# A change to a kernel

A Trainium2 kernel in raw Bass. Each change is traced through the code before it is run; then its result is given, and at the end why.

## The inputs

From the reference program:

~~~python
kernel_name = 'mk_macaron_d2_jaxref_r8_782ae7'
~~~

The reference program's inputs, by name, type and shape:

~~~text
L0_attn_hidden_states: float32 [1, 1024, 256]
L0_attn_Wq: float32 [256, 256]
L0_attn_Wk: float32 [256, 256]
L0_attn_Wv: float32 [256, 256]
L0_attn_Wo: float32 [256, 256]
L0_attn_learnable_bias: float32 [32, 128]
L0_attn_softmax_offset: float32 [32]
L0_ffn_gate_cp: float32 [2033]
L0_ffn_up_cp: float32 [2033]
L0_ffn_down_cp: float32 [2033]
L1_attn_w_q: float32 [256, 2048]
L1_attn_w_kv: float32 [256, 1024]
L1_attn_w_dense: float32 [2048, 256]
L1_ffn_w_gate_up: float32 [2048, 256]
L1_ffn_w_proj: float32 [256, 1024]
~~~

## The kernel

This version passes the check below. Parts that the changes do not touch are left out, as marked.

~~~python
from contextlib import ExitStack
import numpy as np
import concourse.bass as bass
from concourse import mybir
F32 = mybir.dt.float32
F32R = mybir.dt.float32r
BF16 = mybir.dt.bfloat16
F16 = mybir.dt.float16
U8 = mybir.dt.uint8
U32 = mybir.dt.uint32
ALU = mybir.AluOpType
ACT = mybir.ActivationFunctionType
AX_X = mybir.AxisListType.X
P = 128
S = 1024
D = 256
TB = S // P
KT = D // P
HALF = 512
# ... lines 20 to 23 left out
BIG = float(2.0 ** 100)
LOWEST = -3.0e38
H0 = 32
D0 = D // H0
BAND = 128
GH = 4
NG = H0 // GH
ROWS = 96
H1 = 16
GR = 4
DH = 128
# ... lines 35 to 52 left out
def shape_constants():
# ... lines 54 to 72 left out
    btab = np.concatenate([hi, hi, lo], axis=1).transpose(1, 0, 2).reshape(ROWS, 2 * P).copy()
    mask = in_next.T.astype(np.uint8)
# ... lines 75 to 77 left out
    inv = (np.float32(1.0) / np.float32(10000.0) ** (np.arange(half, dtype=np.float32) / np.float32(half))).astype(np.float32)
    fr = np.outer(np.arange(S, dtype=np.float32), inv).astype(np.float32)
    c, s = np.cos(fr.astype(np.float64)), np.sin(fr.astype(np.float64))
    rope = np.zeros((S, 2, 2, D0))
    for w, sc in ((0, D0 ** -0.5), (1, 1.0)):
# ... lines 83 to 99 stand in the diff
    k = row // 16 + row % 4 - 1
    return np.clip(first[None, :] + k[:, None], 0, NCTRL - 1)
def element_bytes(dt):
    return {F32: 4, F32R: 4, BF16: 2, F16: 2, U32: 4}[dt]
def build(nc, a):
    ctx = ExitStack()
    with ctx:
        def sem(name):
            return ctx.enter_context(nc.semaphore(name))
        class Zone:
            def __init__(self, at):
                self.at = at
            def __call__(self, name, shape, dt):
# ... lines 113 to 115 left out
                t = nc.alloc_sbuf_tensor_at(name, shape, dt, offset=self.at)
                self.at += -(-n * element_bytes(dt) // 32) * 32
                return t
        with ExitStack() as named:
            bank = [named.enter_context(nc.psum_tensor(f"bank{i}", [P, HALF], F32))[:, :] for i in range(8)]
        pair = [ctx.enter_context(nc.psum_tensor(f"pair{i}", [P, 2 * HALF], F32)) for i in range(2)]
        keep = Zone(16512)
        X = keep("X", [P, TB, D], F32)
        xn = keep("xn", [P, TB, D], F32)
# ... lines 125 to 136 stand in the diff
        rstd = keep("rstd", [P, TB], F32)
        mhalf = keep("mhalf", [P, TB], F32)
        ones = keep("ones", [P, 2], F32)
        rms_v = keep("rms_v", [P, TB], F32)
        rms_r = keep("rms_r", [P, TB], F32)
        zone_a = keep.at
        za = Zone(zone_a)
        W0 = za("W0", [P, 3, 2, KT * INTER], F32R)
        zone_z = za.at
# ... lines 146 to 184 left out
        assert z.at <= zone_f
        z = Zone(zone_q)
        btab = z("btab", [ROWS, 2 * P], F32)
        btabR = z("btabR", [ROWS, 2 * P], F32R)
# ... lines 189 to 191 left out
        assert z.at <= 229344
        gc = Zone(z.at)("gc", [ROWS, NCHUNK], F32)
        z = Zone(zone_z)
# ... lines 195 to 205 stand in the diff
        DEN = z("DEN", [P, TB, GH], F32)
        REC = z("REC", [P, TB, GH], F32)
        offb = z("offb", [P, H0], F32)
        WOA = z("WOA", [P, 2, KT, D], F32R)
        zone_pt = z.at
        PT = z("PT", [P, 2, GH, S], F32)
        assert z.at <= 229344, z.at
        z = Zone(zone_pt)
        rope = z("rope", [P, TB, 2, 2, D0], F32)
        WA = z("WA", [P, 2, KT, 3 * D], F32R)
        t1 = z("t1", [P, 2, 2, H0, D0], F32)
# ... lines 217 to 225 stand in the diff
        KH1 = z("KH1", [P, 2, GR, S], F16)
        VH1 = z("VH1", [P, 2, TB, GR * DH], F16)
        QH1 = z("QH1", [P, 2, S], F16)
        P1 = z("P1", [P, 2, S], F32)
        PT1 = z("PT1", [P, 3, 2, S], F16)
        C1 = z("C1", [P, 2, DH], F32)
        CT1 = z("CT1", [P, 2, S], F32R)
        mx1 = z("mx1", [P, 2], F32)
        nm1 = z("nm1", [P, 2], F32)
        den1 = z("den1", [P, 2], F32)
# ... lines 236 to 254 stand in the diff
            s[name] = sem(name)
        w0_in = [sem(f"w0_in{i}") for i in range(3)]
        xh_in = [sem(f"xh_in{i}") for i in range(2)]
        strip_s = [sem(f"strip_s{i}") for i in range(2)]
        strip_t = [sem(f"strip_t{i}") for i in range(2)]
# ... lines 260 to 266 left out
        for ib in range(TB):
            j0 = max(0, (ib - 1) * P)
            TILES1.append((ib, 0, j0, (ib + 1) * P - j0))
            for c, j in enumerate(range(0, j0, HALF)):
                TILES1.append((ib, c + 1, j, min(HALF, j0 - j)))
        N1 = len(TILES1)
        def tiles2(jb):
            return [(b, max(b * HALF, jb * P), (b + 1) * HALF - max(b * HALF, jb * P)) for b in range(2) if jb * P < (b + 1) * HALF]
# ... lines 275 to 294 stand in the diff
            return sum(1 for u in TQ[:at_tq[use] + 1] if u[0] != "o")
        def wait_tq_bank(eng, use):
            i = at_tq[use]
            if i:
                kind, g, h = TQ[i - 1]
                if kind == "o":
                    eng.wait_ge(s["on"], 2 * g + h + 1)
                else:
                    eng.wait_ge(s["tq_ev"], count_tq(TQ[i - 1]))
# ... lines 304 to 312 left out
        at_rt = {u: i for i, u in enumerate(RT)}
        def count_rt(use):
            return sum(1 for u in RT[:at_rt[use] + 1] if u[0] == use[0])
        def wait_rt_bank(eng, use):
            i = at_rt[use] - 2
            if i >= 0:
                eng.wait_ge(s["tp_lo"] if RT[i][0] == "t" else s["dn_acc"], count_rt(RT[i]))
        block = ctx.enter_context(nc.Block())
# ... lines 321 to 328 stand in the diff
            for r in range(3):
                sp.dma_start(gtab[SEG_ROWS * r:SEG_ROWS * (r + 1), :], a["c_gtab"][SEG_ROWS * r:SEG_ROWS * (r + 1), :]).then_inc(s["sp_gt"], 16)
            for m in range(3):
                if m == 2:
                    sp.wait_ge(s["sp_gc"], 3)
                for r in range(3):
                    sp.dma_start(cprow[SEG_ROWS * r:SEG_ROWS * (r + 1), m % 2, :], a["cp"][m]).then_inc(w0_in[m], 16)
# ... lines 336 to 369 stand in the diff
                    sp.wait_ge(s["q_ops"], 9 * (c - 2) + 1)
                if c < 4:
                    src = a["w_gu"][4 * P * c:4 * P * (c + 1), :].rearrange("(b p) d -> p b d", p=P)
                    sp.dma_start(q_raw[:, c % 2, :].rearrange("p (b d) -> p b d", b=4), src).then_inc(quant_in[c % 2], 16)
                else:
                    sp.dma_start(q_raw[:, c % 2, :], a["w_pj"][P * (c - 4):P * (c - 3), :]).then_inc(quant_in[c % 2], 16)
            sp.wait_ge(s["x_new"], 3 * TB)
            for c in range(5):
                if c >= 2:
                    sp.wait_ge(s["w1_lo"], c - 1)
                src = [a["w_q"][0:P, :], a["w_q"][P:2 * P, :], a["w_kv"].rearrange("(k p) n -> p k n", p=P),
# ... lines 381 to 393 left out
        def _(pool):
# ... lines 395 to 401 left out
            def squares(g):
                for t in range(2 * MT):
                    pool.wait_ge(s["sq"], 2 * MT * g + t + 1)
                    cols = sqa[:, HALF * (t // MT):HALF * (t // MT + 1)]
                    if t % MT == 0:
                        pool.tensor_scalar(cols, sq[:, t % 2, :], 1.0, 0.0, ALU.mult, ALU.add).then_inc(s["sqa"], 1)
                    else:
                        pool.wait_ge(s["sqa"], 2 * MT * g + t)
                        pool.tensor_tensor(cols, cols, sq[:, t % 2, :], ALU.add).then_inc(s["sqa"], 1)
                pool.wait_ge(s["rms_v"], g + 1)
                pool.tensor_tensor(rms_r[:, :], rms_v[:, :], mhalf[:, :], ALU.pow).then_inc(s["rms_r"], 1)
# ... lines 413 to 428 stand in the diff
                    pool.wait_ge(s["vst"], g - 1)
                pool.tensor_scalar(V32[:, g % 2, :, :, 0:D0], V9[:, :, GH * g:GH * (g + 1), :], 1.0, 0.0, ALU.mult, ALU.add).then_inc(s["vst"], 1)
            norm(2)
# ... lines 432 to 437 left out
        def _(act):
            def copy(out, in_):
                return act.activation(out, in_, ACT.Copy)
# ... lines 441 to 487 left out
            def qkv():
                for tb in range(TB):
                    act.wait_ge(s["v_mm"], tb + 1)
                    copy(V9[:, tb, :, :].rearrange("p h d -> p (h d)"), bank[2 + tb % 2][:, 0:D]).then_inc(s["v9"], 1)
                    act.wait_ge(s["rt2"], tb + 1)
                    copy(QKP[:, tb, :, :, 0:D0], t1[:, tb % 2, :, :, :]).then_inc(s["p_hi"], 1)
                    act.wait_ge(s["p_r1"], tb + 1)
                    copy(QKP[:, tb, :, :, D0:2 * D0], t2[:, tb % 2, :, :, :]).then_inc(s["p_mid"], 1)
            tqb = bank[5].bitcast(BF16)
# ... lines 497 to 534 stand in the diff
                if g:
                    act.wait_ge(s["otr"], 2 * g)
                for b in range(2):
                    copy(oS[:, HALF * b:HALF * (b + 1)], bank[6 + b]).then_inc(s["acc_ev"], 1)
# ... lines 539 to 541 left out
            def quant_out(c):
                act.wait_ge(s["q_tr"], c + 1)
                src = bank[4 + c % 2].bitcast(BF16)
# ... lines 545 to 548 left out
            def grouped():
# ... lines 550 to 553 left out
                def scores(n):
                    ib = n % TB
# ... lines 556 to 560 left out
                    act.activation(P1[:, n % 2, 0:P * (ib + 1)], pair[m % 2][:, 0:P * (ib + 1)], ACT.Exp,
                                   bias=nm1[:, n % 2:n % 2 + 1], scale=SCALE1, accum_out=den1[:, n % 2:n % 2 + 1]).then_inc(s["sc_exp"], 1)
# ... lines 563 to 604 left out
        def _(pe):
            def products(out, lhs, rhs, passes, last_kt=KT, first=True, last=True):
                todo = [(k, l, r) for k in range(last_kt) for l, r in passes]
                for i, (k, l, r) in enumerate(todo):
                    ins = pe.matmul(out, lhs(l, k), rhs(r, k), start=first and i == 0, stop=last and i == len(todo) - 1)
                return ins
# ... lines 611 to 617 stand in the diff
                        pe.wait_ge(s["sp_gc"], 3 * (m + 1))
                    view = gcR[:, m % 2, :].rearrange("p (i k) -> p k i", k=KT if m < 2 else MT)
                    rhs = view[:, c // 2, HALF * (c % 2):HALF * (c % 2 + 1)] if m < 2 else view[:, 2 * c:2 * c + 2, :]
                    if j >= 2:
                        pe.wait_ge(s["sp_wf"], j - 1)
                    pe.matmul(bank[4 + j % 2], btabR[:, 0:P], rhs, start=True, stop=True).then_inc(s["sp_a"], 1)
                    if j >= 2:
                        pe.wait_ge(s["sp_pred"], j - 1)
                    pe.matmul(bank[6 + j % 2], btabR[:, P:2 * P], rhs, start=True, stop=True).then_inc(s["sp_b"], 1)
            def transposed(i, ready, per_half):
                for th in range(2):
                    pe.wait_ge(ready, per_half[th])
                    for hh in range(2):
                        for b in range(4):
                            ins = pe.transpose(bank[2 * th + hh][:, P * b:P * (b + 1)], xn[:, 4 * th + b, P * hh:P * (hh + 1)], ident)
# ... lines 633 to 636 left out
            def ffn(f):
# ... lines 638 to 652 left out
                def down(t):
# ... lines 654 to 656 left out
                    for hh in range(2):
                        for i, (l, p) in enumerate(passes):
                            w = W0[:, 2, l, D * k + P * hh:D * k + P * (hh + 1)] if f < 2 else WD1[:, k, P * hh:P * (hh + 1)]
                            ins = pe.matmul(bank[2 * tc + hh], w, (hH if p == 0 else hL)[:, r, :],
                                            start=(k == 0 and i == 0), stop=(k == MT - 1 and i == len(passes) - 1))
                    ins.then_inc(s["down"], 1)
                def back(tc):
                    pe.wait_ge(s["ot"], 4 * f + 2 * tc + 2)
                    for b in range(2):
                        for q in range(2):
                            for hh in range(2):
                                tb = 2 * b + q
                                ins = pe.transpose(bank[2 * tc + b][:, D * q + P * hh:D * q + P * (hh + 1)],
# ... lines 670 to 681 left out
                if g >= 0:
                    pe.wait_ge(s["sqa"], 2 * MT * (g + 1))
                    pe.wait_ge(s["silu"], base + 2 * MT)
                    for tb in range(TB):
                        ins = pe.matmul(bank[4][:, tb:tb + 1], sqa[:, P * tb:P * (tb + 1)], ones[:, 0:1], start=True, stop=True)
# ... lines 687 to 697 left out
                    products(bank[2 + tb % 2][:, 0:D], lambda p, k: ln(p, k, P * tb, P), lambda p, k: WA[:, p, k, 2 * D:3 * D], PASSES3).then_inc(s["v_mm"], 1)
            tqb = bank[5].bitcast(BF16)
            def stack(use):
# ... lines 701 to 736 stand in the diff
                    pe.wait_ge(s["vst"], g + 1)
                    if g:
                        pe.wait_ge(s["acc_ev"], 2 * g)
                for b, i0, ni in tiles2(jb):
                    for h in range(GH):
                        o = i0 - jb * P
                        ins = pe.matmul(bank[6 + b][32 * h:32 * (h + 1), i0 - HALF * b:i0 - HALF * b + ni], V32[:, g % 2, jb, h, :],
                                        PT[:, jb % 2, h, o:o + ni], start=(jb == 0), stop=True, skip_group_check=True)
                ins.then_inc(s["pv"], 1)
            def outputs(g, w):
                pe.wait_ge(s["acc_ev"], 2 * g + w + 1)
                wait_tq_bank(pe, ("o", g, w))
                for b in range(4):
                    ins = pe.transpose(bank[5][:, P * b:P * (b + 1)], oS[:, HALF * w + P * b:HALF * w + P * (b + 1)], ident)
                ins.then_inc(s["otr"], 1)
            def attention():
# ... lines 753 to 785 stand in the diff
            def attention_out():
                transposed(2, s["on"], (2 * NG, 2 * NG))
                pe.wait_ge(s["ln_lo"], 4 * 2 + 4)
                for tb in range(TB):
                    ins = products(bank[4 + tb // 2][:, D * (tb % 2):D * (tb % 2 + 1)], lambda p, k: ln(p, k, P * tb, P),
                                   lambda p, k: WOA[:, p, k, :], PASSES3)
                    if tb % 2:
                        ins.then_inc(s["wo_mm"], 1)
            def quant_turn():
                for c in range(6):
# ... lines 796 to 799 left out
                    for b in range(8):
                        src = q_keep[:, c, D * (b % 4) + P * (b // 4):D * (b % 4) + P * (b // 4 + 1)] if c < 4 else q_keep[:, c, P * b:P * (b + 1)]
                        ins = pe.transpose(dst[:, P * b:P * (b + 1)], src, identb[:, :])
                    ins.then_inc(s["q_tr"], 1)
            def grouped():
                pe.wait_ge(s["ln_lo"], 4 * TR_OF_SUB[4] + 4)
                pe.wait_ge(s["w1_lo"], 5)
                for t in range(16):
                    if t >= 4:
                        pe.wait_ge(s["k_lo"], t - 3)
                    if t < 8:
                        ins = products(bank[t % 4], lambda p, k: WKV1[:, p, k, DH * (t // 2):DH * (t // 2 + 1)],
                                       lambda p, k: ln(p, k, HALF * (t % 2), HALF), PASSES3)
                    else:
                        ins = products(bank[t % 4], lambda p, k: ln(p, k, P * (t - 8), P),
# ... lines 815 to 824 left out
                def scores(n):
                    h, ib = n // TB, n % TB
# ... lines 827 to 830 left out
                    for c in range(1 if ib < 4 else 2):
                        nj = min(HALF, P * (ib + 1) - HALF * c)
                        out = pair[m % 2][:, HALF * c:HALF * c + nj]
                        for i, (l, r) in enumerate(PASSES3):
                            ins = pe.matmul(out, QH1[:, l, P * ib:P * (ib + 1)], KH1[:, r, h // (H1 // GR), HALF * c:HALF * c + nj],
                                            start=(i == 0), stop=(i == 2))
                    ins = pe.matmul(pair[m % 2][:, P * ib:P * (ib + 1)], identb[:, :], causalb[:, :], start=False, stop=True, skip_group_check=True)
# ... lines 838 to 845 left out
                for n in range(-1, STEPS + 5):
# ... lines 847 to 856 left out
                    if 1 <= n <= STEPS:
                        m = n - 1
                        pe.wait_ge(s["sc_exp"], m + 1)
                        for c in range(1 if m % TB < 4 else 2):
                            use = ("t", m, c)
                            wait_rt_bank(pe, use)
                            for b in range(min(4, m % TB + 1 - 4 * c)):
                                ins = pe.transpose(bank[4 + at_rt[use] % 2][:, P * b:P * (b + 1)], P1[:, m % 2, HALF * c + P * b:HALF * c + P * (b + 1)], ident)
                            ins.then_inc(s["tp"], 1)
                    if 3 <= n <= STEPS + 2:
# ... lines 867 to 872 left out
                        for jb in range(nb):
                            for i, (l, r) in enumerate(PASSES3):
                                ins = pe.matmul(bank[6][:, 0:DH], PT1[:, m % 3, l, P * jb:P * (jb + 1)], VH1[:, r, jb, DH * grp:DH * (grp + 1)],
# ... lines 876 to 887 left out
                for b in range(4):
                    for q in range(2):
                        for hh in range(2):
                            tb = 2 * b + q
                            ins = pe.transpose(bank[b][:, D * q + P * hh:D * q + P * (hh + 1)], ACC1[:, hh, P * tb:P * (tb + 1)], ident)
# ... lines 893 to 909 left out
            ffn(3)
        @block.vector
# ... lines 912 to 920 stand in the diff
                def coefficients(m):
                    dve.wait_ge(w0_in[m], 48)
                    if m:
                        dve.wait_ge(s["sp_gc"], 3 * m)
                    dve.tensor_tensor(gc[:, :], gtab[:, :], cprow[:, m % 2, :], ALU.mult).then_inc(s["sp_gc"], 1)
                    dve.wait_ge(s["sp_gc"], 3 * m + 1)
                    if m == 2:
                        dve.wait_ge(s["sp_b"], 4)
                    dve.tensor_copy(gcR[:, m % 2, :], gc[:, :]).then_inc(s["sp_gc"], 1)
                    dve.wait_ge(s["sp_gc"], 3 * m + 2)
                    lo = gcR[SEG_ROWS:2 * SEG_ROWS, m % 2, :]
                    dve.tensor_tensor(lo, gc[SEG_ROWS:2 * SEG_ROWS, :], lo.bitcast(F32), ALU.subtract).then_inc(s["sp_gc"], 1)
# ... lines 933 to 972 left out
            def ffn(f, side=None):
# ... lines 974 to 999 left out
                if g >= 0:
                    dve.wait_ge(s["rs"], g + 1)
                    dve.tensor_scalar(rms_v[:, :], bank[4][:, 0:TB], 4.0 / INTER, 4.0 * RMS_EPS, ALU.mult, ALU.add).then_inc(s["rms_v"], 1)
                    dve.wait_ge(s["rms_r"], g + 1)
# ... lines 1004 to 1017 stand in the diff
                    dve.tensor_tensor(dst[:, 1, :, :], wa_raw[:, :, lo:lo + n], dst[:, 0, :, :].bitcast(F32), ALU.subtract).then_inc(s["wa_lo"], 1)
            def qkv():
                dve.wait_ge(s["off_in"], 32)
                hd = D0 // 2
                def low(tb):
                    dve.wait_ge(s["p_mid"], tb + 1)
                    dve.tensor_tensor(QKP[:, tb, :, :, 2 * D0:3 * D0], t2[:, tb % 2, :, :, :], QKP[:, tb, :, :, D0:2 * D0], ALU.subtract).then_inc(s["p_lo"], 1)
                for tb in range(TB):
# ... lines 1026 to 1038 left out
                    dve.tensor_tensor(t1[:, tb % 2, :, :, :], t1[:, tb % 2, :, :, :], t2[:, tb % 2, :, :, :], ALU.add).then_inc(s["rt2"], 1)
                    if tb:
                        low(tb - 1)
                    dve.wait_ge(s["p_hi"], tb + 1)
# ... lines 1043 to 1063 stand in the diff
                i1 = N1 * v + k
                out = bank[i1 % 2][:, 0:nj]
                mx = MX[:, g % 2, ib, h, slot:slot + 1]
                if slot == 0:
                    if k == 0:
                        dve.wait_ge(strip_s[v % 2], 16 * (v // 2 + 1))
                    dve.wait_ge(s["s1"], i1 + 1)
                    dve.tensor_tensor_reduce(out, out, stripS[:, v % 2, 2 * P - nj:2 * P], 1.0, LOWEST, ALU.add, ALU.max, mx).then_inc(s["s1_max"], 1)
                else:
                    dve.wait_ge(s["s1"], i1 + 1)
                    dve.tensor_reduce(mx, out, AX_X, ALU.max).then_inc(s["s1_max"], 1)
            def maxima(g):
                b, par = 8 * g, g % 2
                dve.wait_ge(s["s1_max"], N1 * GH * (g + 1))
                if g:
                    dve.wait_ge(s["m_ops"], b)
                off = offb[:, GH * g:GH * (g + 1)].unsqueeze(1).broadcast_to([P, TB, GH])
                dve.tensor_reduce(mt[0][:, :, :], MX[:, par, :, :, :], AX_X, ALU.max).then_inc(s["m_ops"], 1)
                dve.wait_ge(s["m_ops"], b + 1)
                dve.tensor_tensor(mt[1][:, :, :], mt[0][:, :, :], off, ALU.max).then_inc(s["m_ops"], 1)
# ... lines 1084 to 1100 stand in the diff
                    dve.wait_ge(s["otr"], i + 1)
                    dve.wait_ge(s["eo"], g + 1)
                    tok = slice(4 * w, 4 * (w + 1))
                    o = bank[5].rearrange("p (b h e) -> p b h e", b=4, h=GH)
                    dve.tensor_tensor(DEN[:, tok, :], o[:, :, :, D0], EO[:, g % 2, tok, :], ALU.add).then_inc(s["den"], 1)
# ... lines 1106 to 1109 left out
                    dve.tensor_tensor(dst, o[:, :, :, 0:D0], REC[:, tok, :].unsqueeze(3).broadcast_to([P, 4, GH, D0]), ALU.mult).then_inc(s["on"], 1)
            def attention():
                expand(0)
# ... lines 1113 to 1128 stand in the diff
            def attention_out():
                transposed(2)
                for tb in range(TB):
                    dve.wait_ge(s["wo_mm"], tb // 2 + 1)
                    dve.tensor_tensor(X[:, tb, :], bank[4 + tb // 2][:, D * (tb % 2):D * (tb % 2 + 1)], X[:, tb, :], ALU.add).then_inc(s["x_new"], 1)
# ... lines 1134 to 1178 left out
            def grouped():
# ... lines 1180 to 1194 left out
                def accumulate(h):
                    for c in range(4):
# ... lines 1197 to 1199 left out
                        src = bank[4 + at_rt[use] % 2]
# ... lines 1201 to 1205 left out
                for n in range(-1, STEPS + 5):
# ... lines 1207 to 1235 left out
                    if n >= 5 and (n - 5) % 4 == 3:
# ... lines 1237 to 1239 left out
                        dve.tensor_tensor(CT1[:, 1, cols], bank[7], CT1[:, 0, cols].bitcast(F32), ALU.subtract).then_inc(s["ct_lo"], 1)
                accumulate(H1 - 1)
                for tb in range(TB):
                    dve.wait_ge(s["fin_tr"], tb // 2 + 1)
                    dve.tensor_tensor(X[:, tb, :], bank[tb // 2][:, D * (tb % 2):D * (tb % 2 + 1)], X[:, tb, :], ALU.add).then_inc(s["x_new"], 1)
# ... lines 1245 to 1251 stand in the diff
            qkv()
            attention()
            attention_out()
# ... lines 1255 to 1262 left out
def kernel(**inputs):
    import concourse.bacc as _bacc
    from concourse.bass_utils import run_bass_kernel_spmd as _run
    x = {n: np.asarray(v) for n, v in inputs.items()}
    rows = control_rows()
# ... lines 1268 to 1279 stand in the diff
    }
    arrays.update(shape_constants())
    nc = _bacc.Bacc("TRN2", target_bir_lowering=False, num_devices=1)
    aps = {}
    for n, v in arrays.items():
        arrays[n] = v = np.ascontiguousarray(v)
        aps[n] = nc.dram_tensor(n, v.shape, mybir.dt.from_np(v.dtype), kind="ExternalInput").ap()
    aps["out"] = nc.dram_tensor("out", (1, S, D), F32, kind="ExternalOutput").ap()
    build(nc, aps)
    return _run(nc, [arrays], core_ids=[0]).results[0]["out"]
~~~

## The check

Each version is built for the chip and then run in the instruction-level simulator with its race detector on. The run must end, and the outputs must be finite and agree with the reference within bounds. A version can fail by a data race, a semaphore race, a deadlock, NaN or inf, wrong values, a read of memory that it has not written, or a refusal by the build. The simulator fills memory that was never written with NaN and refuses most reads of bytes that still belong to an earlier tile.

## Change 1, to the kernel above

~~~diff
--- before.py
+++ after.py
@@ -83,17 +83,11 @@
         rope[:, 0, w] = np.concatenate([c, c], 1) * sc
         rope[:, 1, w] = np.concatenate([-s, s], 1) * sc
     rope = rope.reshape(TB, P, 4 * D0).transpose(1, 0, 2).reshape(P, TB * 4 * D0).astype(np.float32)
-    misc = np.zeros((P, P + 2), np.float32)
-    blocks = np.zeros((P, 2 * P), np.float32)
-    misc[:, 0:P] = np.eye(P)
-    blocks[:, P:2 * P] = np.eye(P)[::-1]
-    blocks[:, 0:P] = np.where(np.arange(P)[:, None] >= np.arange(P)[None, :], 0.0, -BIG)
-    for q in range(3):
-        misc[32 * q:32 * q + 24,  P] = 1.0
-    misc[24:27, P + 1] = 1.0
+    ident = np.eye(P, dtype=np.float32)
+    causal = np.where(np.arange(P)[:, None] >= np.arange(P)[None, :], 0.0, -BIG).astype(np.float32)
     mask_in, mask_dn = (np.ascontiguousarray(v).view(np.uint32) for v in (mask_in, mask_dn))
     return {"c_gtab": gtab, "c_btab": btab, "c_mask_in": mask_in, "c_mask_dn": mask_dn,
-            "c_rope": rope, "c_misc": misc, "c_blocks": blocks}
+            "c_rope": rope, "c_ident": ident, "c_causal": causal}
 def control_rows():
     first, _, _ = spline_grid()
     row = np.arange(SEG_ROWS)
@@ -125,12 +119,10 @@
         ln_zone = keep.at
         lnH = keep("lnH", [P, KT, S], F32R)
         lnL = keep("lnL", [P, KT, S], F32R)
-        misc = keep("misc", [P, P + 2], F32)
-        ident = misc[:, 0:P]
-        kfix = misc[0:ROWS, P:P + 2]
+        ident_t = keep("ident", [P, P], F32)
+        ident = ident_t[:, :]
         identb = keep("identb", [P, P], BF16)
         causalb = keep("causalb", [P, P], BF16)
-        flipb = keep("flipb", [P, P], BF16)
         stats = keep("stats", [P, TB, 6], F32)
         mv = keep("mv", [P, TB, 2], F32)
         veps = keep("veps", [P, TB], F32)
@@ -195,11 +187,14 @@
         QKP = z("QKP", [P, TB, 2, H0, 24], BF16)
         V9 = z("V9", [P, TB, H0, D0], F32)
         V32 = z("V32", [P, 2, TB, GH, 32], F32)
-        QX = z("QX", [P, 2, TB, GH, ROWS], BF16)
+        QX = z("QX", [P, TB, GH, ROWS], BF16)
         KX = z("KX", [P, TB, GH, ROWS], BF16)
-        KTr = z("KTr", [ROWS, 2, GH, S], BF16)
+        KT2 = z("KT2", [ROWS + 3, 2, GH, S], BF16)
         stripS = z("stripS", [P, 2, 2 * P], F32)
-        stripT = z("stripT", [P, 2, GH, 3, 2 * P], BF16)
+        stripT = z("stripT", [P, 2, GH, 2 * P], F32)
+        M3 = z("M3", [P, TB, GH, 3], BF16)
+        MT3 = z("MT3", [3 * GH, S], BF16)
+        oS = z("oS", [P, S], F32)
         MX = z("MX", [P, 2, TB, GH, 3], F32)
         mt = [z(f"mt{i}", [P, TB, GH], F32) for i in range(4)]
         EO = z("EO", [P, 2, TB, GH], F32)
@@ -217,9 +212,7 @@
         t2 = z("t2", [P, 2, 2, H0, D0], F32)
         assert z.at <= 229344, z.at
         z = Zone(ln_zone)
-        QT1 = z("QT1", [ROWS, 2, S], BF16)
-        QT2 = z("QT2", [ROWS, GH, S], BF16)
-        oS = z("oS", [P, S], F32)
+        QT2 = z("QT2", [ROWS + 3, 2, GH, S], BF16)
         assert z.at <= ln_zone + 16384
         wa_raw = Zone(zone_z)("wa_raw", [P, KT, 4 * D], F32)
         z = Zone(zone_f)
@@ -236,19 +229,16 @@
         rec1 = z("rec1", [P, 4], F32)
         assert z.at <= 229344, z.at
         ACC1 = xn[:, :, :].rearrange("p t d -> p (t d)").rearrange("p (k s) -> p k s", k=KT)
-        scr = nc.dram_tensor("band_parts", [3, H0, 3 * P], BF16, kind="Internal").ap()
         z = Zone(zone_z + 48 * 1024)
-        gb = z("gb", [H0, 3 * P], F32)
-        gbp = z("gbp", [H0, 3, 3 * P], BF16)
-        blocks = z("blocks", [P, 2 * P], F32)
+        causal = z("causal", [P, P], F32)
         assert z.at <= zone_f
         s = {}
-        for name in ("x_in w_in cst_in cst pool_cst bnd_in bnd bnd_out off_in sp_cp sp_gc sp_gt sp_mask sp_a sp_b sp_wf sp_pred "
+        for name in ("x_in w_in cst_in cst pool_cst off_in sp_cp sp_gc sp_gt sp_mask sp_a sp_b sp_wf sp_pred "
                      "sp_hi sp_lo "
                      "ln_stats ln_aggr ln_veps ln_rstd ln_xn ln_tr ln_hi ln_lo x_new "
                      "gate up silu h hhi hlo down ot yt sq sqa rs rms_v rms_r "
                      "wa_in wa_hi wa_lo qk_mm v_mm rt1 rt2 rt3 p_hi p_r1 p_mid p_lo v9 "
-                     "kx qx vst strip_in tq tq_ev s1 s1_max m_ops eo s2 s2_exp pv acc_ev otr on wo_mm "
+                     "kx qx vst strip_in tq tq_ev s1 s1_max m_ops eo s2 s2_band m_in s2_exp pv acc_ev otr on wo_mm "
                      "den q_th q_th2 q_abs_ q_ops q_tr q_ev w1_in w1_hi w1_lo "
                      "k_mm k_hi k_lo v_mm1 v_hi v_lo qp qp_hi qp_lo sc sc_mx sc_nm sc_exp "
                      "tp tp_hi tp_lo pv1 rec_ c1 ct ct_hi ct_lo dn dn_acc fin fin_tr out").split():
@@ -275,20 +265,38 @@
         first2 = [sum(GH * len(tiles2(j)) for j in range(jb)) for jb in range(TB + 1)]
         N2 = first2[TB]
         SLOTS = TB * GH
-        PER_SLOT = GH * N1 // SLOTS
-        QX_OPS = 3 + 5 + 1
+        NBAND = GH * TB + GH
+        LOOK1_SLOTS = 24
+        STACK_AT = (4, 10, 16)
+        M_SLOT = 28
+        def look1_tiles(slot):
+            if slot >= LOOK1_SLOTS:
+                return []
+            total = GH * N1
+            return [(k // N1, k % N1) for k in range(total * slot // LOOK1_SLOTS, total * (slot + 1) // LOOK1_SLOTS)]
+        def band_of(i0, ni, jb):
+            return min(2 * P - (i0 - jb * P), ni), i0 - jb * P
+        def count_band(g, jb, h, c):
+            n = NBAND * g
+            for j in range(jb + 1):
+                per_head = sum(1 for _, i0, ni in tiles2(j) if band_of(i0, ni, j)[0] > 0)
+                n += per_head * (GH if j < jb else h)
+            return n + sum(1 for _, i0, ni in tiles2(jb)[:c + 1] if band_of(i0, ni, jb)[0] > 0)
+        QX_OPS = 3 + 5
         TQ = []
         for h in range(GH):
-            TQ += [("k", 0, h), ("q1", 0, h)]
+            TQ += [("k", 0, h), ("q", 0, h)]
+        TQ += [("m", 0, 0)]
         for g in range(NG):
-            TQ += [("q2", g, h) for h in range(GH)]
-            if g + 1 < NG:
-                TQ += [("k", g + 1, 0), ("q1", g + 1, 0)]
+            more = g + 1 < NG
+            if more:
+                TQ += [("k", g + 1, 0), ("q", g + 1, 0)]
             if g:
                 TQ += [("o", g - 1, 0), ("o", g - 1, 1)]
-            if g + 1 < NG:
+            if more:
                 for h in range(1, GH):
-                    TQ += [("k", g + 1, h), ("q1", g + 1, h)]
+                    TQ += [("k", g + 1, h), ("q", g + 1, h)]
+                TQ += [("m", g + 1, 0)]
         TQ += [("o", NG - 1, 0), ("o", NG - 1, 1)]
         at_tq = {u: i for i, u in enumerate(TQ)}
         def count_tq(use):
@@ -321,8 +329,8 @@
         @block.sync
         def _(sp):
             xv = a["hidden"][0].rearrange("(t p) d -> p t d", p=P)
-            sp.dma_start(misc[:, :], a["c_misc"]).then_inc(s["cst_in"], 16)
-            sp.dma_start(blocks[:, :], a["c_blocks"]).then_inc(s["cst_in"], 16)
+            sp.dma_start(ident, a["c_ident"]).then_inc(s["cst_in"], 16)
+            sp.dma_start(causal[:, :], a["c_causal"]).then_inc(s["cst_in"], 16)
             for i in range(2):
                 sp.dma_start(X[:, 4 * i:4 * i + 4, :], xv[:, 4 * i:4 * i + 4, :]).then_inc(xh_in[i], 16)
             sp.dma_start(btab[:, :], a["c_btab"]).then_inc(s["sp_gt"], 16)
@@ -336,34 +344,33 @@
                 if m == 0:
                     sp.dma_start(mask_in[:, :], a["c_mask_in"]).then_inc(s["sp_mask"], 16)
                     sp.dma_start(mask_dn[:, :], a["c_mask_dn"]).then_inc(s["sp_mask"], 16)
-            sp.dma_start(gb[:, :], a["band_fwd"]).then_inc(s["bnd_in"], 16)
-            sp.wait_ge(s["bnd"], 5)
-            for part in range(3):
-                sp.dma_start(scr[part], gbp[:, part, :]).then_inc(s["bnd_out"], 16)
             sp.wait_ge(s["sp_gc"], 9)
             sp.dma_start(wa_raw[:, :, :], a["wqkvo"].rearrange("(k p) n -> p k n", p=P)).then_inc(s["wa_in"], 16)
             sp.wait_ge(s["x_new"], TB)
             sp.dma_start(rope[:, :, :, :, :].rearrange("p t w q d -> p (t w q d)"), a["c_rope"]).then_inc(s["off_in"], 16)
             off = a["off"]
             sp.dma_start(offb[:, :], bass.AP(off.tensor, off.offset, [[0, P], [1, H0]])).then_inc(s["off_in"], 16)
-            sp.wait_ge(s["bnd_out"], 48)
             def strip_first(v):
                 if v >= 2:
                     sp.wait_ge(s["s1_max"], N1 * (v - 1))
                 sp.dma_start(stripS[:, v % 2, :], a["band_rows"][v]).then_inc(strip_s[v % 2], 16)
             def strips_second(g):
                 if g >= 2:
-                    sp.wait_ge(s["s2"], N2 * (g - 1))
+                    sp.wait_ge(s["s2_band"], NBAND * (g - 1))
+                sp.dma_start(stripT[:, g % 2, :, :], a["band_cols"][GH * g:GH * (g + 1)].rearrange("h p c -> p h c")).then_inc(strip_t[g % 2], 16)
+            def maxima_rows(g):
+                sp.wait_ge(s["tq_ev"], count_tq(("m", g, 0)))
                 for h in range(GH):
-                    for part in range(3):
-                        sp.dma_start(stripT[:, g % 2, h, part, :],
-                                     bass.AP(scr.tensor, scr.offset + 3 * P * (H0 * part + GH * g + h), [[1, P], [1, 2 * P]])).then_inc(strip_t[g % 2], 16)
+                    sp.dma_start(QT2[ROWS:ROWS + 3, g % 2, h, :], MT3[3 * h:3 * h + 3, :]).then_inc(s["m_in"], 16)
             for g in range(NG):
                 strip_first(GH * g)
                 strip_first(GH * g + 1)
+                if g:
+                    maxima_rows(g - 1)
                 strips_second(g)
                 strip_first(GH * g + 2)
                 strip_first(GH * g + 3)
+            maxima_rows(NG - 1)
             sp.wait_ge(s["x_new"], 2 * TB)
             for c in range(6):
                 if c >= 2:
@@ -413,16 +420,17 @@
             norm(0)
             norm(1)
             pool.wait_ge(s["x_new"], TB)
-            pool.wait_ge(s["bnd_out"], 48)
             pool.memset(V32[:, :, :, :, :], 0.0).then_inc(s["pool_cst"], 1)
             pool.memset(MX[:, :, :, :, :], LOWEST).then_inc(s["pool_cst"], 1)
-            pool.memset(QX[:, :, :, :, :], 0.0).then_inc(s["pool_cst"], 1)
+            pool.memset(QX[:, :, :, :], 0.0).then_inc(s["pool_cst"], 1)
             pool.memset(KX[:, :, :, :], 0.0).then_inc(s["pool_cst"], 1)
             pool.wait_ge(s["pool_cst"], 6)
+            pool.memset(KT2[ROWS:ROWS + 3, :, :, :], 1.0).then_inc(s["pool_cst"], 1)
+            pool.wait_ge(s["pool_cst"], 7)
             for par in range(2):
                 pool.memset(V32[:, par, :, :, D0:D0 + 1], 1.0).then_inc(s["pool_cst"], 1)
             pool.wait_ge(s["v9"], TB)
-            pool.wait_ge(s["pool_cst"], 8)
+            pool.wait_ge(s["pool_cst"], 9)
             for g in range(NG):
                 if g >= 2:
                     pool.wait_ge(s["pv"], TB * (g - 1))
@@ -497,38 +505,46 @@
             def empty_tq(use):
                 kind, g, h = use
                 act.wait_ge(s["tq"], count_tq(use))
-                if kind == "k":
-                    ins = act.activation(KTr[:, g % 2, h, :], tqb[0:ROWS, :], ACT.Identity, bias=kfix[:, 1:2], scale=kfix[:, 0:1])
+                if kind == "m":
+                    if g:
+                        act.wait_ge(s["m_in"], 16 * GH * g)
+                    copy(MT3[:, :], tqb[0:3 * GH, :]).then_inc(s["tq_ev"], 1)
                 else:
-                    ins = copy(QT1[:, h % 2, :] if kind == "q1" else QT2[:, h, :], tqb[0:ROWS, :])
-                ins.then_inc(s["tq_ev"], 1)
+                    copy((KT2 if kind == "k" else QT2)[0:ROWS, g % 2, h, :], tqb[0:ROWS, :]).then_inc(s["tq_ev"], 1)
+            def maxima(g):
+                act.wait_ge(s["m_ops"], 8 * (g + 1))
+                act.activation(EO[:, g % 2, :, :], mt[3][:, :, :], ACT.Exp).then_inc(s["eo"], 1)
+                empty_tq(("m", g, 0))
             def attention():
                 for h in range(GH):
                     empty_tq(("k", 0, h))
-                    empty_tq(("q1", 0, h))
+                    empty_tq(("q", 0, h))
+                maxima(0)
                 for g in range(NG):
-                    act.wait_ge(s["m_ops"], 8 * (g + 1))
-                    act.activation(EO[:, g % 2, :, :], mt[3][:, :, :], ACT.Exp).then_inc(s["eo"], 1)
-                    for h in range(GH):
-                        empty_tq(("q2", g, h))
+                    more = g + 1 < NG
+                    if more:
+                        empty_tq(("k", g + 1, 0))
+                        empty_tq(("q", g + 1, 0))
                     if g:
                         outputs(g - 1)
-                    if g + 1 < NG:
-                        empty_tq(("k", g + 1, 0))
-                        empty_tq(("q1", g + 1, 0))
                     for slot in range(SLOTS):
                         jb, h = slot // GH, slot % GH
                         tiles = tiles2(jb)
+                        if more and slot == M_SLOT:
+                            maxima(g + 1)
                         for c, (b, i0, ni) in enumerate(tiles):
                             i2 = N2 * g + first2[jb] + len(tiles) * h + c
-                            act.wait_ge(s["s2"], i2 + 1)
+                            if band_of(i0, ni, jb)[0] > 0:
+                                act.wait_ge(s["s2_band"], count_band(g, jb, h, c))
+                            else:
+                                act.wait_ge(s["s2"], i2 + 1)
                             if TB * g + jb >= 2:
                                 act.wait_ge(s["pv"], TB * g + jb - 1)
                             o = i0 - jb * P
                             act.activation(PT[:, jb % 2, h, o:o + ni], bank[2 + i2 % 3][:, 0:ni], ACT.Exp).then_inc(s["s2_exp"], 1)
-                        if g + 1 < NG and slot in (4, 12, 20):
-                            empty_tq(("k", g + 1, slot // 8 + 1))
-                            empty_tq(("q1", g + 1, slot // 8 + 1))
+                        if more and slot in STACK_AT:
+                            empty_tq(("k", g + 1, STACK_AT.index(slot) + 1))
+                            empty_tq(("q", g + 1, STACK_AT.index(slot) + 1))
                 outputs(NG - 1)
             def outputs(g):
                 act.wait_ge(s["pv"], TB * (g + 1))
@@ -611,7 +627,7 @@
             def ln(part, k, lo, n):
                 return (lnH if part == 0 else lnL)[:, k, lo:lo + n]
             def splines():
-                pe.wait_ge(s["cst"], 4)
+                pe.wait_ge(s["cst"], 3)
                 for j in range(12):
                     m, c = j // 4, j % 4
                     if c == 0:
@@ -701,36 +717,28 @@
                 kind, g, h = use
                 wait_tq_bank(pe, use)
                 for tb in range(TB):
-                    src = KX[:, tb, h, :] if kind == "k" else QX[:, g % 2, tb, h, :]
-                    ins = pe.transpose(tqb[0:ROWS, P * tb:P * (tb + 1)], src, identb[:, :])
+                    src = {"k": KX[:, tb, h, :], "q": QX[:, tb, h, :], "m": M3[:, tb, :, :].rearrange("p h q -> p (h q)")}[kind]
+                    ins = pe.transpose(tqb[0:3 * GH if kind == "m" else ROWS, P * tb:P * (tb + 1)], src, identb[:, :])
                 ins.then_inc(s["tq"], 1)
             def look1(g, h, k):
                 ib, _, j0, nj = TILES1[k]
                 i1 = N1 * (GH * g + h) + k
                 if k == 0:
-                    pe.wait_ge(s["tq_ev"], count_tq(("q1", g, h)))
+                    pe.wait_ge(s["tq_ev"], count_tq(("q", g, h)))
                 if i1 >= 2:
                     pe.wait_ge(s["s1_max"], i1 - 1)
-                pe.matmul(bank[i1 % 2][:, 0:nj], QT1[:, h % 2, P * ib:P * (ib + 1)], KTr[:, g % 2, h, j0:j0 + nj],
+                pe.matmul(bank[i1 % 2][:, 0:nj], QT2[0:ROWS, g % 2, h, P * ib:P * (ib + 1)], KT2[0:ROWS, g % 2, h, j0:j0 + nj],
                           start=True, stop=True).then_inc(s["s1"], 1)
             def look2(g, jb, h):
                 tiles = tiles2(jb)
                 for c, (b, i0, ni) in enumerate(tiles):
                     i2 = N2 * g + first2[jb] + len(tiles) * h + c
-                    if jb == 0 and c == 0:
-                        pe.wait_ge(s["tq_ev"], count_tq(("q2", g, h)))
-                        pe.wait_ge(strip_t[g % 2], 16 * 3 * GH * (g // 2 + 1))
+                    if jb == 0 and h == 0 and c == 0:
+                        pe.wait_ge(s["m_in"], 16 * GH * (g + 1))
                     if i2 >= 3:
                         pe.wait_ge(s["s2_exp"], i2 - 2)
-                    out = bank[2 + i2 % 3]
-                    band0 = i0 - jb * P
-                    nband = min(2 * P - band0, ni)
-                    ins = pe.matmul(out[:, 0:ni], KTr[:, g % 2, h, P * jb:P * (jb + 1)], QT2[:, h, i0:i0 + ni], start=True, stop=True)
-                    if nband > 0:
-                        for part in range(3):
-                            ins = pe.matmul(out[:, 0:nband], flipb[:, :], stripT[:, g % 2, h, part, band0:band0 + nband],
-                                            start=False, stop=(part == 2), skip_group_check=True)
-                    ins.then_inc(s["s2"], 1)
+                    pe.matmul(bank[2 + i2 % 3][:, 0:ni], KT2[:, g % 2, h, P * jb:P * (jb + 1)], QT2[:, g % 2, h, i0:i0 + ni],
+                              start=True, stop=True).then_inc(s["s2"], 1)
             def values(g, jb):
                 pe.wait_ge(s["s2_exp"], N2 * g + first2[jb + 1])
                 if jb == 0:
@@ -753,33 +761,36 @@
                 pe.wait_ge(s["qx"], QX_OPS)
                 for h in range(GH):
                     stack(("k", 0, h))
-                    stack(("q1", 0, h))
+                    stack(("q", 0, h))
                     if h:
                         for k in range(N1):
                             look1(0, h - 1, k)
                 for k in range(N1):
                     look1(0, GH - 1, k)
+                pe.wait_ge(s["m_ops"], 8)
+                stack(("m", 0, 0))
                 for g in range(NG):
-                    pe.wait_ge(s["m_ops"], 8 * (g + 1))
-                    for h in range(GH):
-                        stack(("q2", g, h))
-                    if g + 1 < NG:
+                    more = g + 1 < NG
+                    if more:
                         pe.wait_ge(s["qx"], QX_OPS * (g + 2))
                         stack(("k", g + 1, 0))
-                        stack(("q1", g + 1, 0))
+                        stack(("q", g + 1, 0))
                     for slot in range(SLOTS):
                         jb, h = slot // GH, slot % GH
                         if g and slot in (1, 3):
                             outputs(g - 1, slot // 2)
+                        if more and slot == M_SLOT:
+                            pe.wait_ge(s["m_ops"], 8 * (g + 2))
+                            stack(("m", g + 1, 0))
                         look2(g, jb, h)
                         if h == GH - 1 and jb:
                             values(g, jb - 1)
-                        if g + 1 < NG:
-                            for k in range(PER_SLOT * slot, PER_SLOT * (slot + 1)):
-                                look1(g + 1, k // N1, k % N1)
-                            if slot in (4, 12, 20):
-                                stack(("k", g + 1, slot // 8 + 1))
-                                stack(("q1", g + 1, slot // 8 + 1))
+                        if more:
+                            for hk in look1_tiles(slot):
+                                look1(g + 1, *hk)
+                            if slot in STACK_AT:
+                                stack(("k", g + 1, STACK_AT.index(slot) + 1))
+                                stack(("q", g + 1, STACK_AT.index(slot) + 1))
                     values(g, TB - 1)
                 for w in range(2):
                     outputs(NG - 1, w)
@@ -912,9 +923,8 @@
         def _(dve):
             def constants():
                 dve.wait_ge(s["cst_in"], 32)
-                dve.tensor_copy(identb[:, :], misc[:, 0:P]).then_inc(s["cst"], 1)
-                dve.tensor_copy(causalb[:, :], blocks[:, 0:P]).then_inc(s["cst"], 1)
-                dve.tensor_copy(flipb[:, :], blocks[:, P:2 * P]).then_inc(s["cst"], 1)
+                dve.tensor_copy(identb[:, :], ident).then_inc(s["cst"], 1)
+                dve.tensor_copy(causalb[:, :], causal[:, :]).then_inc(s["cst"], 1)
             def splines():
                 dve.wait_ge(s["sp_gt"], 64)
                 dve.tensor_copy(btabR[:, :], btab[:, :]).then_inc(s["cst"], 1)
@@ -1004,14 +1014,6 @@
                 for tb in range(4 if g < 0 else 0, TB):
                     dve.wait_ge(s["yt"], 4 * f + tb // 2 + 1)
                     add_back(tb)
-            def band_parts():
-                dve.wait_ge(s["bnd_in"], 16)
-                for part in range(3):
-                    if part:
-                        dve.wait_ge(s["bnd"], 2 * part - 1)
-                        dve.tensor_tensor(gb[:, :], gb[:, :], gbp[:, part - 1, :], ALU.subtract).then_inc(s["bnd"], 1)
-                        dve.wait_ge(s["bnd"], 2 * part)
-                    dve.tensor_copy(gbp[:, part, :], gb[:, :]).then_inc(s["bnd"], 1)
             def attention_weights():
                 for i, (dst, lo, n) in enumerate(((WA, 0, 3 * D), (WOA, 3 * D, D))):
                     dve.wait_ge(s["wa_hi"], i + 1)
@@ -1043,21 +1045,31 @@
                     dve.tensor_tensor(t2[:, tb % 2, :, :, :], t1[:, tb % 2, :, :, :], QKP[:, tb, :, :, 0:D0], ALU.subtract).then_inc(s["p_r1"], 1)
                 low(TB - 1)
                 dve.wait_ge(s["p_lo"], TB)
-                dve.wait_ge(s["pool_cst"], 8)
+                dve.wait_ge(s["pool_cst"], 9)
             def expand(g):
                 heads = slice(GH * g, GH * (g + 1))
                 if g >= 1:
                     dve.wait_ge(s["tq"], count_tq(("k", g - 1, GH - 1)))
                 for r in range(3):
                     dve.tensor_copy(KX[:, :, :, 32 * r:32 * r + 24], QKP[:, :, 1, heads, :]).then_inc(s["qx"], 1)
-                if g >= 2:
-                    dve.wait_ge(s["tq"], count_tq(("q2", g - 2, GH - 1)))
+                if g >= 1:
+                    dve.wait_ge(s["tq"], count_tq(("q", g - 1, GH - 1)))
                 for r in range(3):
                     n = 24 - 8 * r
-                    dve.tensor_copy(QX[:, g % 2, :, :, 32 * r:32 * r + n], QKP[:, :, 0, heads, 8 * r:24]).then_inc(s["qx"], 1)
+                    dve.tensor_copy(QX[:, :, :, 32 * r:32 * r + n], QKP[:, :, 0, heads, 8 * r:24]).then_inc(s["qx"], 1)
                     if r:
-                        dve.tensor_copy(QX[:, g % 2, :, :, 32 * r + n:32 * r + 24], QKP[:, :, 0, heads, 0:8 * r]).then_inc(s["qx"], 1)
-                dve.memset(QX[:, g % 2, :, :, 24:27], 0.0).then_inc(s["qx"], 1)
+                        dve.tensor_copy(QX[:, :, :, 32 * r + n:32 * r + 24], QKP[:, :, 0, heads, 0:8 * r]).then_inc(s["qx"], 1)
+            def band(g, jb, h):
+                if jb == 0 and h == 0:
+                    dve.wait_ge(strip_t[g % 2], 16 * (g // 2 + 1))
+                tiles = tiles2(jb)
+                for c, (b, i0, ni) in enumerate(tiles):
+                    n, at = band_of(i0, ni, jb)
+                    if n > 0:
+                        i2 = N2 * g + first2[jb] + len(tiles) * h + c
+                        dve.wait_ge(s["s2"], i2 + 1)
+                        out = bank[2 + i2 % 3][:, 0:n]
+                        dve.tensor_tensor(out, out, stripT[:, g % 2, h, at:at + n], ALU.add).then_inc(s["s2_band"], 1)
             def maximum(g, h, k):
                 ib, slot, j0, nj = TILES1[k]
                 v = GH * g + h
@@ -1084,17 +1096,17 @@
                 dve.wait_ge(s["m_ops"], b + 2)
                 dve.tensor_scalar(mt[0][:, :, :], mt[1][:, :, :], -1.0, None, ALU.mult).then_inc(s["m_ops"], 1)
                 dve.wait_ge(s["m_ops"], b + 3)
-                dve.wait_ge(s["qx"], QX_OPS * (g + 1))
-                dve.tensor_copy(QX[:, par, :, :, 24], mt[0][:, :, :]).then_inc(s["m_ops"], 1)
                 if g:
+                    dve.wait_ge(s["tq"], count_tq(("m", g - 1, 0)))
                     dve.wait_ge(s["eo"], g)
+                dve.tensor_copy(M3[:, :, :, 0], mt[0][:, :, :]).then_inc(s["m_ops"], 1)
                 dve.tensor_tensor(mt[3][:, :, :], mt[0][:, :, :], off, ALU.add).then_inc(s["m_ops"], 1)
                 dve.wait_ge(s["m_ops"], b + 4)
-                dve.tensor_tensor(mt[2][:, :, :], mt[0][:, :, :], QX[:, par, :, :, 24], ALU.subtract).then_inc(s["m_ops"], 1)
+                dve.tensor_tensor(mt[2][:, :, :], mt[0][:, :, :], M3[:, :, :, 0], ALU.subtract).then_inc(s["m_ops"], 1)
                 dve.wait_ge(s["m_ops"], b + 6)
-                dve.tensor_copy(QX[:, par, :, :, 25], mt[2][:, :, :]).then_inc(s["m_ops"], 1)
+                dve.tensor_copy(M3[:, :, :, 1], mt[2][:, :, :]).then_inc(s["m_ops"], 1)
                 dve.wait_ge(s["m_ops"], b + 7)
-                dve.tensor_tensor(QX[:, par, :, :, 26], mt[2][:, :, :], QX[:, par, :, :, 25], ALU.subtract).then_inc(s["m_ops"], 1)
+                dve.tensor_tensor(M3[:, :, :, 2], mt[2][:, :, :], M3[:, :, :, 1], ALU.subtract).then_inc(s["m_ops"], 1)
             def outputs(g, w):
                 if True:
                     i = 2 * g + w
@@ -1113,16 +1125,20 @@
                 for h in range(GH):
                     for k in range(N1):
                         maximum(0, h, k)
+                maxima(0)
                 expand(1)
                 for g in range(NG):
-                    maxima(g)
+                    more = g + 1 < NG
                     for slot in range(SLOTS):
-                        if g + 1 < NG:
-                            for k in range(PER_SLOT * slot, PER_SLOT * (slot + 1)):
-                                maximum(g + 1, k // N1, k % N1)
+                        band(g, slot // GH, slot % GH)
+                        if more:
+                            for hk in look1_tiles(slot):
+                                maximum(g + 1, *hk)
+                            if slot == LOOK1_SLOTS - 1:
+                                maxima(g + 1)
                         if slot in (1, 3) and g:
                             outputs(g - 1, slot // 2)
-                        if slot == 24 and g + 2 < NG:
+                        if slot == STACK_AT[-1] + 2 and g + 2 < NG:
                             expand(g + 2)
                 for w in range(2):
                     outputs(NG - 1, w)
@@ -1245,7 +1261,6 @@
             constants()
             splines()
             norm(0)
-            band_parts()
             ffn(0)
             norm(1)
             attention_weights()
@@ -1268,12 +1283,13 @@
     bias = x["L0_attn_learnable_bias"]
     big = np.full((H0, P - 1), -BIG, np.float32)
     zero = np.zeros((H0, P + 1), np.float32)
+    strip = P - 1 - np.arange(P)[:, None] + np.arange(2 * P)
     arrays = {
         "hidden": x["L0_attn_hidden_states"],
         "cp": np.stack([x[f"L0_ffn_{n}_cp"][rows] for n in ("gate", "up", "down")]),
         "wqkvo": np.concatenate([x[f"L0_attn_W{n}"].T for n in "qkvo"], axis=1),
-        "band_fwd": np.concatenate([big, bias, zero], axis=1),
-        "band_rows": np.concatenate([zero[:, :P], bias[:, ::-1], big, big[:, :1]], axis=1)[:, P - 1 - np.arange(P)[:, None] + np.arange(2 * P)],
+        "band_rows": np.concatenate([zero[:, :P], bias[:, ::-1], big, big[:, :1]], axis=1)[:, strip],
+        "band_cols": np.concatenate([big, bias, zero], axis=1)[:, strip],
         "off": x["L0_attn_softmax_offset"],
         "w_gu": x["L1_ffn_w_gate_up"], "w_pj": x["L1_ffn_w_proj"],
         "w_q": x["L1_attn_w_q"], "w_kv": x["L1_attn_w_kv"], "w_dense": x["L1_attn_w_dense"],
~~~

### Trace

1. Hunks in order.
- Constants: `c_misc` and `c_blocks` become `c_ident` and `c_causal`.
- Keep zone: `misc` becomes `ident_t`; `kfix` and `flipb` go.
- `QX` loses its parity. `KTr` becomes `KT2` [99,2,4,1024]. `stripT` becomes fp32. `M3` and `MT3` are new, and `oS` moves. `QT1` goes and `QT2` becomes [99,2,4,1024] in the ln zone.
- `scr`, `gb` and `gbp` go. Semaphores `s2_band` and `m_in` are new, the `bnd*` ones go.
- Schedule: `LOOK1_SLOTS`, `STACK_AT`, `M_SLOT`, `count_band`, `QX_OPS` 8, a new `TQ` order.
- SP: fp32 strips, `maxima_rows`. Pool: ones rows, counts 7 and 9. ACT, PE and DVE loops are reordered. The band add moves from PE to DVE.
- Host: `band_cols`.

2. Space. `QX` -6144 bytes, `stripT` 12288 to 8192 (-4096), `KT2` stays 16384, `M3` +192, `MT3` +2048, `oS` +4096: net -3904. The keep zone shrinks too. `QT2` is 2*4*1024*2 = 16384 bytes, exactly `ln_zone + 16384`, so that assert holds.

3. `causal` sits at zone_z+49152. `QKP` 24576, `V9` 8192, `V32` 8192 and `QX` 6144 end at 47104, so it now lies under `KX`. Pool's memset of `KX` follows `pool.wait_ge(s["x_new"], TB)`, which DVE raises after its `constants()`. The removed `bnd_out` wait guarded only the removed DMAs out of `gbp`.

4. Constant counts. `cst`: `identb`, `causalb`, `btabR` give 3, matching `pe.wait_ge(s["cst"], 3)`. `cst_in` gets 32 from two DMAs. Other `cst` waits, if any, lie in lines left out. `pool_cst`: 6 through `KX`, the ones memset gives 7, two `V32` columns give 9; Pool and DVE both wait for 9.

5. Values of look2. `KT2` rows 96..98 are 1.0 in both parities; `QT2` rows 96..98 hold three bf16 parts of -m. `M3` is [h,q], so transposed row 3h+q and `MT3[3 * h:3 * h + 3]` agree. The old rows 24..26 stay zero from the Pool memsets, so look1 over 0:96 is unaffected. The ones start at partition 96 with three partitions, and a K=99 bf16 contraction fits 128 rows.

6. Does `band_cols` address the right bias? `strip[p,c] = 127 - p + c`; with c-p = i-j the index is 127+(i-j): negative distances hit the 127 `big` entries, 0..127 hit `bias`, later ones zero. The largest index is 382 of 384. For jb=3, tile (1,512,512) gives at=128, n=128, columns 128..255: correct.

7. Band count. Per head, jb 0,1,2 give one each (the second tile has n = -256, -128, 0), jb 3 gives two, jb 4..7 one each: 9, times 4 = 36 = `NBAND`. `count_band(0,3,0,1)` = 12+0+2 = 14; DVE's issue order gives the same: 12 before, then the two of head 0.

8. Banks 2..4. PE writes i2 after `s2_exp` i2-2, that is after exp i2-3. DVE adds after `s2` i2+1; ACT reads after `s2_band`, or after `s2` where no band exists. So the bank passes PE, DVE, ACT, PE, each by a semaphore attached to an engine instruction. The add takes one PSUM input and one SBUF input, fp32 out, which VectorE may do.

9. `TQ` order against PE and ACT. PE before the loop: k0,q0..k3,q3,m. In group g: k,q for head 0; outputs at slots 1 and 3; k,q at 4, 10, 16; m at 28. The list says k0,q0,o,o,k1..q3,m. ACT has the same non-o order. The last group has only the two o uses, and `("o",6,0)` follows `("m",7,0)`, whose `tq_ev` ACT raised at slot 28 of g=6.

10. Look1 supply. Tiles per ib are 1,1,2,2,2,2,3,3: N1=16, 64 per group. 64*6//24=16, 64*12//24=32, 64*18//24=48, so heads 1..3 start in slots 6, 12, 18, after the stacks at 4, 10, 16. Slot 23 ends at 64, and `maxima(g + 1)` follows there, before PE's wait at slot 28.

11. Could the parity buffers be overwritten early? `k(g+1,0)` replaces `KT2` data of g-1. PE issues that stack after all look2(g-1), matmuls complete in order, and ACT waits on `tq`. `QT2` rows 0:96 follow suit. `maxima_rows(g)` writes rows 96:99 after `tq_ev` of m(g), whose transposes follow look2(g-2). For g=0 the lnH/lnL readers are qkv matmuls, before the first stack.

12. `MT3` reuse: ACT waits `m_in` 64g, all four earlier DMAs, and the next four issue only after its copy. PE waits 64(g+1), every increment to date, so partial DMA increments cannot satisfy it.

13. `maxima` on DVE: M3 part 0 raises b+4, `mt[3]` b+5, `mt[2]` b+6, then b+7, b+8. Reads of `M3` columns 0 and 1 wait for b+4 and b+7. Reuse of `M3` waits `tq` of m(g-1), of `mt[3]` waits `eo` g. Is EO overwritten before its reader? ACT writes parity g+1 at slot 28 of g; DVE read parity g-1 at slots 1 and 3, ahead of the `m_ops` 8(g+2) which ACT awaits.

14. `expand`: copies are 3+5 = 8 = `QX_OPS`. The single `QX` waits `tq` of q(g-1,3). `expand(g+2)` at slot 18 needs q(g+1,3), stacked at slot 16.

15. SP cycle question. g=1: strips 4 and 5 need `s1_max` 48 and 64, met by group 0's look1 before the loop; then `maxima_rows(0)`, needing only `maxima(0)`. Strip 6 needs 80, reached in loop g=0 once `m_in` is 64. g=2: strip 9 needs 128, met by slot 23; `maxima_rows(1)` needs slot 28; `strips_second(2)` needs 36 bands. Strip 10 is wanted only in slot 12 of loop g=1. Nothing closes a cycle. The `strip_t` wait 16(g//2+1) fits one DMA per group.

16. PE and ACT at a group's head: ACT empties k,q, then `outputs(g-1)` on `pv` 8g, already issued; PE's slot 1 waits for `acc_ev`. DVE's slot 1 outputs follow band and look1 work PE has supplied or can supply. Slot 3 waits for `on` from slot 1. `oS` reuse keeps its `otr` wait.

17. Shifted addresses of `WOA`, `WA` and `rope` against ffn buffers depend partly on omitted lines; the rope load still waits for `x_new` TB.

18. Weighing: no fault found in the printed lines. The riskiest new access is the DMA into `QT2[ROWS:ROWS+3]`, closed by `pe.wait_ge(s["m_in"], 16 * GH * (g + 1))` for its reader and by the `tq_ev` wait for its source. What remains is the unseen overlaps. A pass is forecast.

Verdict before the run: it passes the check (chance of passing: 85 in 100).

### Result

The version passed the check.

## Why change 1 passed

A near version failed with a data race:

~~~text
RaceCondition: Serialization hazard (Pool instruction with Q7 core 6 writing SBUF partitions 96-111 then Pool instruction with Q7 core 0 writing SBUF partitions 96-111): the earlier instruction is Pool instruction #15 and engine Pool is only synchronized with Pool instructions through #9 when the current instruction issues; two Q7 cores both reading, or both writing, the same 16 SBUF partitions at the same time can corrupt data and hang the Pool engine (seen on trn2 hardware). Make the Pool engine wait for the earlier instruction's completion before it issues the current one.
Earlier instruction:
[cut]
~~~

From that version to this one:

~~~diff
--- before.py
+++ after.py
@@ -425,4 +425,5 @@
             pool.memset(QX[:, :, :, :], 0.0).then_inc(s["pool_cst"], 1)
             pool.memset(KX[:, :, :, :], 0.0).then_inc(s["pool_cst"], 1)
+            pool.wait_ge(s["pool_cst"], 6)
             pool.memset(KT2[ROWS:ROWS + 3, :, :, :], 1.0).then_inc(s["pool_cst"], 1)
             pool.wait_ge(s["pool_cst"], 7)
~~~

The easiest place to break is Pool's new ones memset. `pool.memset(KX[:, :, :, :], 0.0)` starts at partition 0, so Q7 core 6 writes partitions 96 to 111. `pool.memset(KT2[ROWS:ROWS + 3, :, :, :], 1.0)` starts at partition 96, so core 0 writes there. They write different bytes of the same 16 partitions.

The Trainium skill's GPSIMD Engine Reference says consecutive Pool instructions are no barrier between cores. The message gives the deciding rule: two cores must not write the same 16 partitions at once, and Pool must wait for the earlier completion.

Here `pool.wait_ge(s["pool_cst"], 6)` stands between the two. The near version lacks only that line. Its message names core 6 then core 0 on 96-111, with Pool synchronized only through #9 while the earlier instruction is #15. That instruction is likely the `KX` memset, as the pair is cut.

The next wait, for 7, covers the opposite change: core 0 at 96 in `KT2`, then core 6 in the `V32` column memsets. Removing that one was not run. In the kernel before the change the wait for 6 already stood before those column memsets, and every memset printed there started at partition 0.

On a chip. No chip run of this version is shown, and a pass in the simulator leaves that open.

The trace in hindsight. The forecast was right. Step 4 came nearest: it counted 6 through `KX`, 7 after the ones memset and 9 after the two `V32` columns. It never asked which Q7 core serves partition 96, so the wait for 6 was counted but not shown to be needed. Step 18 placed the riskiest access at the DMA into `QT2`, while the near version's run failed on the `KT2` memset. The first two of the six `pool_cst` increments lie in left-out lines. Step 17 left overlaps with the ffn buffers open; the pass settles them for the simulator.

To carry over. When a Pool instruction with a nonzero start partition is added, count its Q7 cores from that start and check that a completion wait separates it from neighbouring Pool instructions in which another core writes the same 16 partitions, even where the bytes differ.
